# A change to a kernel

A Trainium2 kernel in raw Bass. Each change is traced through the code before it is run; then its result is given, and at the end why.

## The inputs

From the reference program:

~~~python
kernel_name = 'mk_vit_tower_postln_d1_tok_img768_r4_0e045a'
~~~

The reference program's inputs, by name, type and shape:

~~~text
x: float32 [64, 3, 224, 224]
L0_tok_W: float32 [192, 768]
L0_attn_log_slope: float32 [12]
L0_attn_Wq: float32 [192, 192]
L0_attn_Wk: float32 [192, 192]
L0_attn_Wv: float32 [192, 192]
L0_attn_Wo: float32 [192, 192]
L0_attn_Wg1: float32 [192, 16]
L0_attn_Wg2: float32 [16, 192]
L0_attn_ln_w: float32 [192]
L0_attn_ln_b: float32 [192]
L0_ffn_slots: float32 [64, 192]
L0_ffn_scale: float32 [64]
L0_ffn_fc1_weight: float32 [64, 192, 768]
L0_ffn_fc1_bias: float32 [64, 768]
L0_ffn_fc2_weight: float32 [64, 768, 192]
L0_ffn_fc2_bias: float32 [64, 192]
L0_ffn_norm_weight: float32 [192]
~~~

## The kernel

This version passes the check below. Parts that the changes do not touch are left out, as marked.

~~~python
from contextlib import ExitStack
import concourse.bass as bass
from concourse import mybir
F32 = mybir.dt.float32
F32R = mybir.dt.float32r
ALU = mybir.AluOpType
ACT = mybir.ActivationFunctionType
AX = mybir.AxisListType.X
NB, C_IN, IMG, PATCH = 64, 3, 224, 16
GRID = IMG // PATCH
TOK = GRID * GRID
T = TOK // 2
PT = 2 * TOK
NP = NB // 2
D = 192
KP = PATCH * PATCH * C_IN // 128
G = D // 2
H = 12
HD = D // H
HG = H // 2
RANK = 16
ZL, ZT = 32, 64
ZK = ZT + RANK
S = 64
F = 768
FH = F // 2
FJ = F // 128
NU = S // 2
RING = 6
TURNS, REST = NU // RING, NU % RING
# ... lines 31 to 46 stand in the diff
    comb_dram = nc.dram_tensor("comb_dram", [NP, 128, TOK], F32, kind="Internal").ap()
    y2_dram = nc.dram_tensor("y2_dram", [S, 2, NP, D], F32, kind="Internal").ap()
    y2_rows = y2_dram.rearrange("(u s) a p d -> u (s a p) d", s=2)
    out_v = out.rearrange("b t d -> (b t) d").rearrange("(p x m) d -> p m x d", x=4, m=T)
    with ExitStack() as ctx:
        def sb(name, shape):
            return ctx.enter_context(nc.sbuf_tensor(name, shape, F32))
        def sem(name):
            return ctx.enter_context(nc.semaphore(name))
        ps = ctx.enter_context(nc.psum_tensor("ps", [128, 8, BANK], F32))
        yT = sb("yT", [G, 2, S, NB])
        ident = sb("ident", [128, 128])
        b2 = sb("b2", [128, D])
        region_at = nc.sbuf_base
        assert region_at % 32 == 0, region_at
        fence = sb("fence", [128, REGION])
        def placer(at):
            at = [at]
            def place(name, shape, dtype=F32):
                size = 4
                for n in shape[1:]:
                    size *= n
                t = nc.alloc_sbuf_tensor_at(name, shape, dtype, offset=at[0])
                at[0] += -(-size // 32) * 32
                assert at[0] <= region_at + 4 * fence.shape[1], (name, at[0] - region_at)
                return t
            return place
        place = placer(region_at)
        x_sb = place("x_sb", [128, KP, PT])
        xh, xl = place("xh", [128, KP, PT], F32R), place("xl", [128, KP, PT], F32R)
        wh, wl = place("wh", [128, KP, D], F32R), place("wl", [128, KP, D], F32R)
        wqh, wql = place("wqh", [G, 2, D + RANK], F32R), place("wql", [G, 2, D + RANK], F32R)
        wkh, wkl = place("wkh", [G, 2, D], F32R), place("wkl", [G, 2, D], F32R)
# ... lines 80 to 99 stand in the diff
        dist, steps = place("dist", [T, T]), place("steps", [G, T])
        place = placer(region_at)
        w1v, w2v = [], []
        for n in range(RING):
            w1v.append(place(f"w1v{n}", [128, 2, 2, F]))
            w2v.append(place(f"w2v{n}", [128, 2, FJ, D]))
        hg = place("hg", [128, F])
        hgT = place("hgT", [128, FJ, 128])
        y2st = place("y2st", [128, 2, D])
        ybuf = place("ybuf", [G + 1, 2, 2, 2, NB])
        place = placer(region_at)
        y2r = place("y2r", [128, NP, D])
        place = placer(region_at + REST * 4 * (4 * F + 2 * FJ * D))
        cbuf, h2r = place("cbuf", [128, DEEP, TOK]), place("h2r", [T, DEEP, 4, D])
        y2b = place("y2b", [128, DEEP, D])
        res, o_sb = place("res", [T, DEEP, 4, D]), place("o_sb", [T, DEEP, 4, D])
        og = sb("og", [G, 2, PT])
        hb = sb("hb", [T, 4, D])
        t2 = sb("t2", [T, 4, D])
        tok = t2
        h2 = sb("h2", [T, 4, D])
        xn = sb("xn", [T, 4, D])
# ... lines 122 to 128 stand in the diff
        qdec = sb("qdec", [G, 2, T])
        lnw, lnb, nw = sb("lnw", [T, D]), sb("lnb", [T, D]), sb("nw", [T, D])
        slst = sb("slst", [S, 4])
        st1, mv1 = sb("st1", [T, 4, 6]), sb("mv1", [T, 4, 2])
        st2, mv2 = sb("st2", [T, 4, 6]), sb("mv2", [T, 4, 2])
        rstd1, rstd2, rr, ms = (sb(n, [T, 4]) for n in ("rstd1", "rstd2", "rr", "ms"))
        ss, nrm, invn = (sb(n, [T, 4]) for n in ("ss", "nrm", "invn"))
        expo = sb("expo", [128, 4, 4])
        ve = sb("ve", [128, 3 + DEEP, 4])
        Ls, Es, Dn = sb("Ls", [128, TOK]), sb("Es", [128, TOK]), sb("Dn", [128, TOK])
        lmx, lneg, lsum, lrec = (sb(n, [128, 1]) for n in ("lmx", "lneg", "lsum", "lrec"))
        DT = sb("DT", [T, 2, 128])
        Lc, Ec, Cn = (sb(n, [T, 4, S]) for n in ("Lc", "Ec", "Cn"))
        cmx, csum, crec = (sb(n, [T, 4]) for n in ("cmx", "csum", "crec"))
        ysb = sb("ysb", [128, D])
        warm = sb("warm", [1, 2])
        cst = sb("cst", [128, TOK])
        st3, mv3 = sb("st3", [T, DEEP, 4, 6]), sb("mv3", [T, DEEP, 4, 2])
        rstd3, nb3 = sb("rstd3", [T, DEEP, 4]), sb("nb3", [T, DEEP, 4])
        first_loaded, gst_zeroed = sem("first_loaded"), sem("gst_zeroed")
        loaded, ident_st, mask_st, dist_st = sem("loaded"), sem("ident_st"), sem("mask_st"), sem("dist_st")
        expo_st = sem("expo_st")
        zeroed, dec_exp, dec_rdy = sem("zeroed"), sem("dec_exp"), sem("dec_rdy")
        wo_halved, ones_rdy = sem("wo_halved"), sem("ones_rdy")
        sl_st, slT_mm, slT_sb = sem("sl_st"), sem("slT_mm"), sem("slT_sb")
        x_loaded = sem("x_loaded")
        hT_mm, hT_sb = sem("hT_mm"), sem("hT_sb")
# ... lines 156 to 170 stand in the diff
        pv_mm, og_sb = sem("pv_mm"), sem("og_sb")
        wo_mm = sem("wo_mm")
        mv1_rdy, rstd1_rdy = sem("mv1_rdy"), sem("rstd1_rdy")
        t1_rdy, t2_rdy = sem("t1_rdy"), sem("t2_rdy")
        mv2_rdy, rstd2_rdy = sem("mv2_rdy"), sem("rstd2_rdy")
        ms_rdy, rr_rdy = sem("ms_rdy"), sem("rr_rdy")
        ve1_rdy, ve2_rdy, ve3_rdy, ve4_rdy = (sem(n) for n in ("ve1_rdy", "ve2_rdy", "ve3_rdy", "ve4_rdy"))
        h2_rdy, xn_rdy, ss_rdy = sem("h2_rdy"), sem("xn_rdy"), sem("ss_rdy")
        nrm_rdy, invn_rdy, tok_rdy = sem("nrm_rdy"), sem("invn_rdy"), sem("tok_rdy")
        h2_stored = sem("h2_stored")
# ... lines 181 to 199 left out
        def phase1(eng, step):
# ... lines 201 to 203 left out
            with eng.Fori(3, NP - 1) as i:
                step(i, True, True, True, True, True)
            step(NP - 1, True, True, True, True, False)
            step(NP, False, True, True, True, False)
            step(NP + 1, False, False, True, True, False)
# ... lines 209 to 216 left out
        def phase3(eng, step):
            for n in range(DEEP):
                step(n, n, 0)
            with eng.Fori(1, NP // DEEP) as w:
# ... lines 221 to 226 left out
        def _(sp):
            first = [(slope[:, :], log_slope.partition_broadcast(T)), (rslope[:, :], row_slope), (wst[:, :, :], W)]
            assert len(first) == N_FIRST
            loads = [
                (wqst[:, :, 0:D], Wq), (wqst[:, :, D:D + RANK], Wg1), (wkst[:, :, :], Wk), (wv[:, :, :], Wv),
                (lnb[:, :], ln_b.partition_broadcast(T)), (wo[:, :, :], Wo), (lnw[:, :], ln_w.partition_broadcast(T)),
                (nw[:, :], norm_w.partition_broadcast(T)), (sl[:, :], slots), (slst[:, 3:4], scale),
                (b2[0:S, :], fc2b), (b2[S:128, :], fc2b),
            ] + [(gst[r:r + RANK, :], Wg2) for r in (0, ZL, ZT)]
            assert len(loads) == N_LOADS
            for dst, src in first:
                sp.dma_start(dst, src).then_inc(first_loaded, 16)
            sp.dma_start(x_sb[:, :, :], xT[0]).then_inc(x_loaded, 16)
            sp.wait_ge(gst_zeroed, 1)
            for dst, src in loads:
                sp.dma_start(dst, src).then_inc(loaded, 16)
            def load_weights(u, n):
                sp.dma_start(w1v[n][0:G + 1], fc1[u]).then_inc(w_loaded[n], 16)
                sp.dma_start(w2v[n][:, :, :, :], fc2[u]).then_inc(w_loaded[n], 16)
            def store_h2(j):
                sp.wait_ge(h2_rdy, 4 * j + 4)
                sp.dma_start(h2_dram[j], h2[:, :, :]).then_inc(h2_stored, 16)
            def store_comb(j):
                sp.wait_ge(cb_sb, j + 1)
                sp.dma_start(comb_dram[j], cst[:, :]).then_inc(comb_stored, 16)
            def load_x(i):
                sp.wait_ge(xl_rdy, KP * i)
                sp.dma_start(x_sb[:, :, :], xT[i]).then_inc(x_loaded, 16)
            load_x(1)
            def step(i, c, d):
                if c:
                    store_h2(i - 1)
                load_x(i + 2)
# ... lines 260 to 265 stand in the diff
            store_h2(NP - 3)
# ... lines 267 to 285 stand in the diff
                sp.dma_start(cbuf[:, n], comb_dram[p]).then_inc(cbuf_loaded[n], 16)
            def load_h2(p, n):
                sp.dma_start(h2r[:, n], h2_dram[p]).then_inc(h2r_loaded[n], 16)
            def slot_step(u, n, more):
                sp.wait_ge(y2st_rdy, u + 1)
                sp.dma_start(y2_rows[u], y2st[:, n % 2, :]).then_inc(y2_stored[n % 2], 16)
                if more:
                    load_weights(u + RING, n)
            with sp.Fori(0, TURNS - 1) as v:
# ... lines 295 to 298 left out
            sp.wait_ge(h2_stored, 16 * NP)
            sp.wait_ge(comb_stored, 16 * NP)
# ... lines 301 to 305 left out
            for par in range(2):
                sp.wait_ge(y2_stored[par], 16 * NU // 2)
            for n in range(DEEP):
                c = slice(n * NP // DEEP, (n + 1) * NP // DEEP)
                for a in range(2):
                    sp.dma_start(y2r[64 * a:64 * a + 64, c, :], y2_dram[:, a, c, :]).then_inc(y2r_loaded[n], 16)
            with sp.Fori(0, NP // DEEP - 1) as w:
                for n in range(DEEP):
                    p = DEEP * w + n
                    sp.wait_ge(cmb_mm, p + 1)
                    load_comb(p + DEEP, n)
                    sp.wait_ge(res_rdy, p + 1)
                    load_h2(p + DEEP, n)
            for n in range(DEEP):
                sp.wait_ge(out_stored[n], 16 * (NP // DEEP))
        @block.gpsimd
        def _(pool):
# ... lines 323 to 333 left out
            pool.wait_ge(mask_st, 1)
            pool.affine_select(out=mask[:, :], in_=mask[:, :], compare_op=ALU.is_ge, fill=0.0, base=0,
                               pattern=[[-HD, HG]], channel_multiplier=1).then_inc(mask_st, 1)
            pool.wait_ge(mask_st, 2)
            pool.affine_select(out=mask[:, :], in_=mask[:, :], compare_op=ALU.is_ge, fill=0.0, base=HD - 1,
                               pattern=[[HD, HG]], channel_multiplier=-1).then_inc(mask_st, 1)
            pool.wait_ge(dist_st, 3)
            pool.tensor_scalar(dist[:, :], dist[:, :], 0.0, None, ALU.max).then_inc(dist_st, 1)
            def split_x(i, chunks):
                for k in chunks:
                    pool.wait_ge(xh_rdy, 2 * i + k // (KP // 2) + 1)
                    pool.tensor_tensor(xl[:, k], x_sb[:, k], xh[:, k].bitcast(F32), ALU.subtract)\
                        .then_inc(xl_rdy, 1)
            split_x(0, range(KP))
            pool.wait_ge(dec_exp, H)
            pool.affine_select(out=dec[:, :, :], in_=dec[:, :, :], compare_op=ALU.is_ge, fill=0.0, base=0,
                               pattern=[[0, H], [1, T]], channel_multiplier=-1).then_inc(dec_rdy, 1)
            pool.wait_ge(sl_st, 1)
            pool.wait_ge(expo_st, 4)
            pool.tensor_tensor(slst[:, 1:2], slst[:, 0:1], expo[0:S, 1, 0:1], ALU.pow).then_inc(sl_st, 1)
            pool.wait_ge(sl_st, 2)
            pool.tensor_scalar(slst[:, 1:2], slst[:, 1:2], EPS, None, ALU.max).then_inc(sl_st, 1)
            def step(i, a, c, d, d_before, more):
                if c:
                    first_norm(i - 1)
                if d and not a:
                    dispatch_shift(i - 2)
# ... lines 361 to 384 stand in the diff
                    second_norm(i - 1)
                if d and a:
                    dispatch_shift(i - 2)
                if c:
                    square_norm(i - 1)
                if d and a:
                    dispatch_weights(i - 2)
                if more:
                    split_x(i + 1, range(KP // 2))
                if d and a:
                    combine_weights(i - 2)
                if more:
# ... lines 397 to 405 stand in the diff
                    pool.wait_ge(mv1_rdy, 4 * j + 2 * x + 2)
                    pool.tensor_tensor(ve[0:T, 0, c], mv1[:, c, 1], expo[0:T, 3, c], ALU.add).then_inc(ve1_rdy, 1)
                    pool.wait_ge(ve1_rdy, 2 * j + x + 1)
                    pool.tensor_tensor(rstd1[:, c], ve[0:T, 0, c], expo[0:T, 0, c], ALU.pow).then_inc(rstd1_rdy, 1)
            def second_norm(j):
                pool.wait_ge(mv2_rdy, 4 * j + 4)
                pool.tensor_tensor(ve[0:T, 1], mv2[:, :, 1], expo[0:T, 3], ALU.add).then_inc(ve2_rdy, 1)
                pool.wait_ge(ve2_rdy, j + 1)
                pool.tensor_tensor(rstd2[:, :], ve[0:T, 1], expo[0:T, 0], ALU.pow).then_inc(rstd2_rdy, 1)
            def square_norm(j):
                pool.wait_ge(rstd2_rdy, j + 1)
                pool.tensor_tensor(ms[:, :], mv2[:, :, 1], rstd2[:, :], ALU.mult).then_inc(ms_rdy, 1)
                pool.wait_ge(ms_rdy, 2 * j + 1)
                pool.tensor_tensor(ms[:, :], ms[:, :], rstd2[:, :], ALU.mult).then_inc(ms_rdy, 1)
# ... lines 420 to 423 left out
            def tokens(j):
# ... lines 425 to 427 left out
                for t in range(4):
                    pool.tensor_tensor(tok[0:T, t], xn[0:T, t], invn[:, t:t + 1].to_broadcast([T, D]), ALU.mult)\
                        .then_inc(tok_rdy, 1)
            def dispatch_shift(j):
                pool.wait_ge(lmx_rdy, j + 1)
                pool.tensor_tensor(lneg[:, :], lmx[:, :], expo[:, 2, 0:1], ALU.mult).then_inc(lneg_rdy, 1)
            def dispatch_weights(j):
                pool.wait_ge(lrec_rdy, j + 1)
                pool.tensor_tensor(Dn[:, :], Es[:, :], lrec[:, 0:1].to_broadcast([128, TOK]), ALU.mult).then_inc(Dn_rdy, 1)
            def combine_weights(j):
                pool.wait_ge(crec_rdy, j + 1)
                pool.tensor_tensor(Cn[:, :, :], Ec[:, :, :], crec[:, :].unsqueeze(2).to_broadcast([T, 4, S]),
                                   ALU.mult).then_inc(Cn_rdy, 1)
            phase1(pool, step)
            pool.wait_ge(yT_sb, 2 * NP)
            def slot_step(u, n, v):
                if not (isinstance(u, int) and u < 2):
                    pool.wait_ge(fc1_mm, u - 1)
                src = yT[:, :, :, :].rearrange("p k (u s) b -> p k u s b", s=2)
                pool.tensor_copy(ybuf[0:G, n % 2], src[:, :, u]).then_inc(ybuf_rdy, 1)
# ... lines 448 to 460 left out
            with pool.Fori(0, NP // DEEP - 1) as w:
# ... lines 462 to 465 left out
                    bias(p + DEEP, n)
            for n in range(DEEP):
                out_rstd(NP - DEEP + n, n)
        @block.scalar
        def _(act):
            act.wait_ge(first_loaded, 16 * N_FIRST)
            act.wait_ge(dist_st, 4)
            for h in range(H):
                act.activation(dec[:, h, :], dist[:, :], ACT.Exp, scale=slope[:, h:h + 1]).then_inc(dec_exp, 1)
# ... lines 475 to 481 stand in the diff
            def round_x(i, k):
                act.wait_ge(x_loaded, 16 * i + 16)
                c = slice(k * KP // 2, (k + 1) * KP // 2)
                act.activation(xh[:, c], x_sb[:, c], ACT.Copy).then_inc(xh_rdy, 1)
            for k in range(2):
                round_x(0, k)
            def step(i, a, c, d, d_before, more):
                if a:
                    act.wait_ge(hT_mm, 2 * i + 1)
                    act.activation(hT[:, 0], ps[0:G, 0, 0:PT], ACT.Copy).then_inc(hT_sb, 1)
                    act.wait_ge(hT_sb, 2 * i + 1)
                    act.activation(hTh[:, 0], hT[:, 0], ACT.Copy).then_inc(hTh_rdy, 1)
                if d:
                    act.wait_ge(tokT_mm, i - 1)
                    act.activation(tokT[:, :, :], ps[0:G, 5:7, 0:PT], ACT.Copy).then_inc(tokT_sb, 1)
                if a:
                    act.wait_ge(hT_mm, 2 * i + 2)
                    act.activation(hT[:, 1], ps[0:G, 1, 0:PT], ACT.Copy).then_inc(hT_sb, 1)
                    act.wait_ge(hT_sb, 2 * i + 2)
                    act.activation(hTh[:, 1], hT[:, 1], ACT.Copy).then_inc(hTh_rdy, 1)
                    use_table(ACT.Silu)
# ... lines 503 to 528 stand in the diff
                if more:
                    round_x(i + 1, 0)
                if a:
                    if c:
                        act.wait_ge(og_sb, 2 * i)
                    for g in range(2):
                        act.wait_ge(g_mm, 2 * i + g + 1)
                        act.activation(gt[:, g], ps[0:G, g, 0:PT], ACT.Tanh, scale=0.5).then_inc(g_sb, 1)
                if d:
                    use_table(ACT.Exp)
# ... lines 539 to 550 left out
            def dispatch(j, d_before):
                act.wait_ge(dt_mm, j + 1)
                act.activation(DT[:, :, :], ps[0:T, 1, 0:256].rearrange("p (c s) -> p c s", c=2),
                               ACT.Copy).then_inc(DT_sb, 1)
                act.wait_ge(y_mm, j + 1)
                act.activation(ysb[:, :], ps[:, 7, 0:D], ACT.Copy).then_inc(y_sb, 1)
                if d_before:
                    act.wait_ge(comb_stored, 16 * j)
                act.wait_ge(cb_mm, j + 1)
                act.activation(cst[:, :], ps[:, 4, 0:TOK], ACT.Copy).then_inc(cb_sb, 1)
                act.wait_ge(yT_mm, j + 1)
                for k in range(2):
# ... lines 563 to 572 stand in the diff
                act.activation(hg[:, :].rearrange("p (x f) -> p x f", x=2), ps[:, 0:2, 0:FH], ACT.Gelu)\
                    .then_inc(gelu_rdy, 1)
            phase2(act, slot_step)
            def out_step(p, n, w):
                act.wait_ge(nb3_rdy, p + 1)
                act.wait_ge(rstd3_rdy, p + 1)
                if not at_start(w):
                    act.wait_ge(out_stored[n], 16 * w)
                for t in range(4):
                    act.activation(o_sb[:, n, t], res[:, n, t], ACT.Identity,
                                   bias=nb3[:, n, t:t + 1], scale=rstd3[:, n, t:t + 1]).then_inc(o_rdy, 1)
                act.wait_ge(o_rdy, 4 * p + 4)
                act.dma_start(out_v[p], o_sb[:, n]).then_inc(out_stored[n], 16)
            phase3(act, out_step)
        @block.vector
        def _(dve):
            dve.memset(ident[:, :], 0.0).then_inc(ident_st, 1)
            dve.memset(mask[:, :], 1.0).then_inc(mask_st, 1)
            for n, e in enumerate((-0.5, 0.5, -1.0, EPS)):
                dve.memset(expo[:, n], e).then_inc(expo_st, 1)
            dve.memset(gst[:, :], 0.0).then_inc(gst_zeroed, 1)
            dve.memset(warm[:, :], 0.0).then_inc(zeroed, 1)
# ... lines 595 to 600 stand in the diff
            dve.tensor_tensor(wl[:, :, :], wst[:, :, :], wh[:, :, :].bitcast(F32), ALU.subtract).then_inc(w_split, 1)
            dve.wait_ge(loaded, 16 * N_LOADS)
            dve.tensor_copy(wqh[:, :, :], wqst[:, :, :]).then_inc(w_split, 1)
            dve.tensor_copy(wkh[:, :, :], wkst[:, :, :]).then_inc(w_split, 1)
            dve.tensor_copy(gw[:, :], gst[:, :]).then_inc(w_split, 1)
            dve.wait_ge(w_split, 5)
            dve.tensor_tensor(wql[:, :, :], wqst[:, :, :], wqh[:, :, :].bitcast(F32), ALU.subtract).then_inc(w_split, 1)
            dve.tensor_tensor(wkl[:, :, :], wkst[:, :, :], wkh[:, :, :].bitcast(F32), ALU.subtract).then_inc(w_split, 1)
            low = slice(ZT, ZK)
            dve.tensor_tensor(gw[low, :], gst[low, :], gw[low, :].bitcast(F32), ALU.subtract).then_inc(w_split, 1)
            dve.tensor_scalar(wo[0:G], wo[0:G], 0.5, None, ALU.mult).then_inc(wo_halved, 1)
            dve.tensor_tensor_reduce(out=slq[:, :], in0=sl[:, :], in1=sl[:, :], scale=1.0, scalar=0.0,
                                     op0=ALU.mult, op1=ALU.add, accum_out=slst[:, 0:1]).then_inc(sl_st, 1)
            dve.wait_ge(sl_st, 3)
            dve.reciprocal(slst[:, 2:3], slst[:, 1:2]).then_inc(sl_st, 1)
            dve.wait_ge(sl_st, 4)
            dve.tensor_scalar(slq[:, :], sl[:, :], slst[:, 2:3], slst[:, 3:4], ALU.mult, ALU.mult)\
                .then_inc(sl_st, 1)
# ... lines 619 to 621 left out
            dve.wait_ge(mask_st, 3)
# ... lines 623 to 628 left out
            def first_norm(j, x, d):
# ... lines 630 to 635 left out
                for t in (2 * x, 2 * x + 1):
                    dve.wait_ge(mv1_rdy, 4 * j + t + 1)
                    dve.scalar_tensor_tensor(t2[0:T, t], ps[0:T, 2 + x, (t % 2) * D:(t % 2) * D + D],
                                             mv1[:, t, 0:1], lnw[:, :], ALU.subtract, ALU.mult)\
                        .then_inc(t1_rdy, 1)
            def residual(j, x):
                dve.wait_ge(rstd1_rdy, 2 * j + x + 1)
                for t in (2 * x, 2 * x + 1):
                    dve.wait_ge(t1_rdy, 4 * j + t + 1)
                    dve.scalar_tensor_tensor(t2[0:T, t], t2[0:T, t], rstd1[:, t:t + 1], hb[0:T, t],
                                             ALU.mult, ALU.add).then_inc(t2_rdy, 1)
# ... lines 647 to 653 left out
            def second_norm(j):
# ... lines 655 to 658 left out
                for t in range(4):
                    dve.tensor_scalar(h2[0:T, t], t2[0:T, t], mv2[:, t, 0:1], rstd2[:, t:t + 1],
                                      ALU.subtract, ALU.mult).then_inc(h2_rdy, 1)
            def slot_tokens(j, d):
                dve.wait_ge(rr_rdy, j + 1)
                if d:
                    dve.wait_ge(y_mm, j)
                for t in range(4):
                    dve.wait_ge(h2_rdy, 4 * j + t + 1)
                    dve.scalar_tensor_tensor(xn[0:T, t], h2[0:T, t], rr[:, t:t + 1], nw[:, :],
                                             ALU.mult, ALU.mult).then_inc(xn_rdy, 1)
                for t in range(4):
                    dve.wait_ge(xn_rdy, 4 * j + t + 1)
                    dve.tensor_tensor_reduce(out=tok[0:T, t], in0=xn[0:T, t], in1=xn[0:T, t], scale=1.0,
                                             scalar=0.0, op0=ALU.mult, op1=ALU.add,
# ... lines 674 to 698 stand in the diff
                dve.scalar_tensor_tensor(og[:, g], gt[:, g], 1.0, ps[0:G, 5 + g, 0:PT],
                                         ALU.add, ALU.mult).then_inc(og_sb, 1)
            def maxima(j):
                dve.wait_ge(Ls_rdy, j + 1)
                dve.reduce_max(lmx[:, :], Ls[:, :], AX).then_inc(lmx_rdy, 1)
                dve.wait_ge(lt_mm, j + 1)
                lt = ps[0:T, 7, 256:512].rearrange("p (x s) -> p x s", s=S)
                dve.reduce_max(cmx[:, :], lt, AX).then_inc(cmx_rdy, 1)
                dve.wait_ge(cmx_rdy, j + 1)
                dve.tensor_tensor(Lc[:, :, :], lt, cmx[:, :].unsqueeze(2).to_broadcast([T, 4, S]),
                                  ALU.subtract).then_inc(Lc_rdy, 1)
            def sums(j):
# ... lines 711 to 713 left out
                dve.reduce_sum(csum[:, :], Ec[:, :, :], AX).then_inc(csum_rdy, 1)
                dve.wait_ge(csum_rdy, j + 1)
                dve.reciprocal(crec[:, :], csum[:, :]).then_inc(crec_rdy, 1)
            def low_h(i, g):
                dve.wait_ge(hTh_rdy, 2 * i + g + 1)
                dve.tensor_tensor(hTl[:, g], hT[:, g], hTh[:, g].bitcast(F32), ALU.subtract).then_inc(hTl_rdy, 1)
            def step(i, a, c, d, d_before, more):
# ... lines 721 to 733 left out
                        sums(i - 2)
                    residual_statistics(i - 1, 0)
                    if not a:
                        residual_statistics(i - 1, 1)
                if a:
                    low_h(i, 1)
                    if c:
                        first_norm(i - 1, 1, d)
                    dve.wait_ge(q_mm, 2 * i + 2)
# ... lines 743 to 751 stand in the diff
                    dve.tensor_tensor(hb[:, :, :].rearrange("p (x t) d -> p x t d", x=2),
# ... lines 753 to 769 stand in the diff
                                      mask[:, :].unsqueeze(1).unsqueeze(3).to_broadcast([G, 4, HG, HD]),
# ... lines 771 to 777 stand in the diff
                    decay(i, 2)
                if d and a:
                    sums(i - 2)
                if c:
                    second_norm(i - 1)
                if a:
                    decay(i, 3)
                    gated(i, 0)
                if c:
# ... lines 787 to 790 left out
            dve.wait_ge(yT_mm, NP)
# ... lines 792 to 819 left out
            def shift(p, n):
                dve.wait_ge(rstd3_rdy, p + 1)
                dve.scalar_tensor_tensor(nb3[:, n], mv3[:, n, :, 0], -1.0, rstd3[:, n],
                                         ALU.mult, ALU.mult).then_inc(nb3_rdy, 1)
            phase3(dve, out_step)
            shift(NP - 1, DEEP - 1)
        @block.tensor
        def _(pe):
            pe.wait_ge(w_split, 2)
            def product(out, hi, lo, x_hi, x_lo, start, stop):
                pe.matmul(out, hi, x_lo, start=start, stop=False)
                pe.matmul(out, lo, x_hi, start=False, stop=False)
                return pe.matmul(out, hi, x_hi, start=False, stop=stop)
            def project(i, g, hi, lo, done, more=0):
                for k in range(2):
                    pe.wait_ge(hTl_rdy, 2 * i + k + 1)
                    c = slice(g * G, (g + 1) * G + more)
                    mm = product(ps[0:G + more, g, 0:PT], hi[:, k, c], lo[:, k, c], hTh[:, k], hTl[:, k],
                                 k == 0, k == 1)
                mm.then_inc(done, 1)
            def gate(i):
                pe.wait_ge(k_sb, 2 * i + 2)
                pe.wait_ge(zh_rdy, 2 * i + 2)
                pe.wait_ge(zl_rdy, i + 1)
                for g in range(2):
                    pe.matmul(ps[0:G, g, 0:PT], gw[:, g * G:(g + 1) * G], zs[:, :], start=True, stop=True)\
                        .then_inc(g_mm, 1)
            def slots_turned():
                pe.wait_ge(ident_st, 2)
                pe.wait_ge(sl_st, 5)
# ... lines 850 to 859 left out
            def embed(i, g, c):
                if c:
                    pe.wait_ge(g_sb, 2 * i - 1 + g)
                for k in range(KP):
                    if g == 0:
                        pe.wait_ge(xl_rdy, KP * i + k + 1)
                    c = slice(g * G, (g + 1) * G)
                    mm = product(ps[0:G, g, 0:PT], wh[:, k, c], wl[:, k, c], xh[:, k], xl[:, k],
                                 k == 0, k == KP - 1)
# ... lines 869 to 895 stand in the diff
                for a in range(2):
                    for g in range(2):
                        mm = pe.transpose(ps[0:T, 5, a * D + g * G:a * D + (g + 1) * G],
                                          kT[:, g, a * TOK:a * TOK + T], ident[0:G, 0:G])
                mm.then_inc(kt_mm, 1)
            def states(i):
                pe.wait_ge(kts_rdy, i + 1)
                pe.wait_ge(v_sb, 2 * i + 2)
                for g, a in ORDER:
                    v = vpad[:, 2 * a].rearrange("p (j q d) -> p j q d", q=4, d=HD)
                    mm = pe.matmul(ps[0:G, 6, (2 * g + a) * G:(2 * g + a + 1) * G]
                                   .rearrange("p (j q d) -> p j q d", q=2, d=HD),
                                   kts[:, a, g * G:(g + 1) * G], v[:, 3 * g:3 * g + 3, 0:4:3, :],
                                   start=True, stop=True)
                mm.then_inc(s_mm, 1)
            def values(i, k):
# ... lines 912 to 918 stand in the diff
                    for odd in range(2):
# ... lines 920 to 926 stand in the diff
                            mm = pe.matmul(out[b], state[:, 2 * g + a, 32 * b:32 * b + 32], qd[:, g, a],
                                           start=False, stop=True)
                mm.then_inc(pv_mm, 1)
            def slot_inputs_turned(j):
                pe.wait_ge(y_sb, j + 1)
                for k in range(2):
                    mm = pe.transpose(ps[0:G, 7, 128 * k:128 * k + 128], ysb[:, k * G:(k + 1) * G], ident[:, :])
                mm.then_inc(yT_mm, 1)
            def combine_turned(j):
# ... lines 936 to 946 left out
            def logits(j):
                pe.wait_ge(tokT_sb, j + 1)
                for k in range(2):
                    for a in range(2):
                        mm = pe.matmul(ps[64 * a:64 * a + 64, 7, 0:TOK], slT[:, k, :],
                                       tokT[0:G, k, a * TOK:(a + 1) * TOK], start=(k == 0), stop=(k == 1))
# ... lines 953 to 971 left out
            def step(i, a, c, d, d_before, more):
# ... lines 973 to 984 left out
                if a:
# ... lines 986 to 1001 left out
                    project(i, 1, wqh, wql, q_mm, more=RANK)
                    for g in range(2):
                        pe.wait_ge(q_sb, 2 * i + g + 1)
                        if g == 1:
                            pe.wait_ge(z_sb, i + 1)
                        project(i, g, wkh, wkl, k_mm)
                    for t in range(4):
# ... lines 1009 to 1014 left out
                        for k in range(2):
                            mm = pe.matmul(ps[0:T, 4 + 3 * (t // 2), (t % 2) * D:(t % 2) * D + D],
                                           hT[:, k, t * T:(t + 1) * T], wv[:, k], start=(k == 0), stop=(k == 1))
# ... lines 1018 to 1021 left out
                if d:
                    if a:
                        pe.wait_ge(v_sb, 2 * i + 2)
# ... lines 1025 to 1054 left out
            pe.wait_ge(cb_sb, NP)
# ... lines 1056 to 1103 left out
def kernel(**inputs):
# ... lines 1105 to 1108 left out
    x = g["x"].reshape(NP, 2, C_IN, GRID, PATCH, GRID, PATCH).transpose(0, 4, 6, 2, 1, 3, 5)
    arrays = {
        "xT": x.reshape(NP, KP, 128, PT).transpose(0, 2, 1, 3),
        "W": g["L0_tok_W"].T.reshape(KP, 128, D).transpose(1, 0, 2),
# ... lines 1113 to 1116 left out
        "Wg1": g["L0_attn_Wg1"].reshape(2, G, RANK).transpose(1, 0, 2),
# ... lines 1118 to 1123 left out
        "scale": g["L0_ffn_scale"].reshape(S, 1),
# ... lines 1125 to 1137 left out
    out = nc.dram_tensor("out", [NB, TOK, D], F32, kind="ExternalOutput").ap()
# ... lines 1139 to 1141 left out
~~~

## The check

Each version is built for the chip and then run in the instruction-level simulator with its race detector on. The run must end, and the outputs must be finite and agree with the reference within bounds. A version can fail by a data race, a semaphore race, a deadlock, NaN or inf, wrong values, a read of memory that it has not written, or a refusal by the build. The simulator fills memory that was never written with NaN and refuses most reads of bytes that still belong to an earlier tile.

## Change 1, to the kernel above

~~~diff
--- before.py
+++ after.py
@@ -31,16 +31,12 @@
 assert RING % 2 == 0 and REST % 2 == 0
 DEEP = 4
 REGION = 36240
-QM_AT = 4 * (3 * KP * PT + 2 * KP * D + 2 * 2 * (2 * D + RANK) + 9 * 2 * PT)
+STAGE_AT = 4 * 24640
 BANK = 512
 EPS = 1e-5
 ORDER = [(0, 0), (0, 1), (1, 0), (1, 1)]
-UH = HG // 2
-LOW = 2
-EARLY = (3, 2)
-UNIT = [(0, 0), (UH, 0), (0, 1), (UH, 1)]
-UNITS = len(UNIT)
-SC_BANKS = 3
+PAIRS = HG // 2
+SC_AT = 2
 def vit_tower(nc, xT, W, Wq, Wk, Wv, Wo, Wg1, Wg2, log_slope, row_slope, ln_w, ln_b, slots, scale, fc1, fc2, fc2b,
               norm_w, out):
     h2_dram = nc.dram_tensor("h2_dram", [NP, T, 4, D], F32, kind="Internal").ap()
@@ -80,20 +76,17 @@
         hT = place("hT", [G, 2, PT])
         hTh, hTl = place("hTh", [G, 2, PT], F32R), place("hTl", [G, 2, PT], F32R)
         kT = place("kT", [G, 2, PT])
-        kh, kl = place("kh", [G, 2, PT], F32R), place("kl", [G, 2, PT], F32R)
-        qT, ql = place("qT", [G, 2, PT]), place("ql", [G, 2, PT])
-        qh = place("qh", [G, 2, PT], F32R)
-        qmh, qml = place("qmh", [G, 2, HG, PT], F32R), place("qml", [G, 2, HG, PT], F32R)
-        qd = place("qd", [G, 2, 2, T])
+        qm = place("qm", [G, 2, 2, PT])
+        zt, zs, gw = place("zt", [RANK, PT]), place("zs", [ZK, PT], F32R), place("gw", [ZK, D], F32R)
+        kts = place("kts", [T, 2, D])
+        wv = place("wv", [G, 2, D])
+        qs, qd = place("qs", [G, 2, 2, T]), place("qd", [G, 2, 2, T])
+        state = place("state", [G, 4, G])
         vpad = place("vpad", [T, 4, H * 32])
         dec = place("dec", [T, H, T])
         gt = place("gt", [G, 2, PT])
-        zt, zs, gw = place("zt", [RANK, PT]), place("zs", [ZK, PT], F32R), place("gw", [ZK, D], F32R)
-        kts = place("kts", [T, 2, D])
-        state = place("state", [G, 4, G])
-        wv = place("wv", [G, 2, D])
-        p_sb = place("p_sb", [T, 2, UNITS, UH * T])
-        place = placer(region_at + QM_AT)
+        p_sb = place("p_sb", [T, 2, 2, HG * T])
+        place = placer(region_at + STAGE_AT)
         wst = place("wst", [128, KP, D])
         wqst, wkst, gst = place("wqst", [G, 2, D + RANK]), place("wkst", [G, 2, D]), place("gst", [ZK, D])
         sl, slq = place("sl", [S, D]), place("slq", [S, D])
@@ -122,7 +115,7 @@
         tokT = sb("tokT", [G, 2, PT])
         wo = sb("wo", [G, 2, D])
         slT = sb("slT", [G, 2, S])
-        mask = sb("mask", [G, HG])
+        mask, parity = sb("mask", [G, HG]), sb("parity", [G, 2])
         slope, rslope = sb("slope", [T, H]), sb("rslope", [G, 2])
         left = sb("left", [T, 1])
         kdec = sb("kdec", [T, H])
@@ -156,15 +149,12 @@
         xh_rdy, xl_rdy = sem("xh_rdy"), sem("xl_rdy")
         hTh_rdy, hTl_rdy = sem("hTh_rdy"), sem("hTl_rdy")
         k_mm, k_sb = sem("k_mm"), sem("k_sb")
-        kh_rdy, kl_rdy = sem("kh_rdy"), sem("kl_rdy")
-        qh_rdy, ql_rdy, qd_rdy = sem("qh_rdy"), sem("ql_rdy"), sem("qd_rdy")
+        qd_rdy, parity_rdy = sem("qd_rdy"), sem("parity_rdy")
         kt_mm, kts_rdy, s_mm, s_sb = sem("kt_mm"), sem("kts_rdy"), sem("s_mm"), sem("s_sb")
         w_split, tables = sem("w_split"), sem("tables")
         z_sb, zh_rdy, zl_rdy = sem("z_sb"), sem("zh_rdy"), sem("zl_rdy")
         g_mm, g_sb = sem("g_mm"), sem("g_sb")
         q_mm, q_sb = sem("q_mm"), sem("q_sb")
-        qmh_rdy, dqmh_rdy = sem("qmh_rdy"), sem("dqmh_rdy")
-        qml_rdy, qml1_rdy = sem("qml_rdy"), sem("qml1_rdy")
         v_mm, v_sb = sem("v_mm"), sem("v_sb")
         ht_mm, hb_sb = sem("ht_mm"), sem("hb_sb")
         sc_mm, p_rdy = sem("sc_mm"), sem("p_rdy")
@@ -260,6 +250,8 @@
                 if d:
                     store_comb(i - 2)
             step(0, False, False)
+            sp.wait_ge(k_mm, 2)
+            load_weights(5, 5)
             step(1, True, False)
             with sp.Fori(2, NP - 2) as i:
                 step(i, True, True)
@@ -267,19 +259,17 @@
             store_comb(NP - 4)
             sp.wait_ge(hT_mm, 2 * NP)
             load_weights(0, 0)
-            sp.wait_ge(g_mm, 2 * NP)
+            sp.wait_ge(k_mm, 2 * NP)
             load_weights(1, 1)
             store_h2(NP - 2)
-            sp.wait_ge(sc_mm, 4 * UNITS * NP)
+            sp.wait_ge(sc_mm, 4 * NP)
             load_weights(2, 2)
             store_comb(NP - 3)
-            sp.wait_ge(qd_rdy, 2 * NP)
-            load_weights(3, 3)
-            load_weights(4, 4)
             store_comb(NP - 2)
             sp.wait_ge(pv_mm, 4 * NP)
+            load_weights(4, 4)
             sp.wait_ge(og_sb, 2 * NP)
-            load_weights(5, 5)
+            load_weights(3, 3)
             store_h2(NP - 1)
             store_comb(NP - 1)
             def load_comb(p, n):
@@ -361,24 +351,17 @@
                     dispatch_weights(i - 2)
                     combine_weights(i - 2)
                 if a:
-                    for g in range(2):
-                        pool.wait_ge(qh_rdy, 2 * i + g + 1)
-                        pool.tensor_tensor(ql[:, g], qT[:, g], qh[:, g].bitcast(F32), ALU.subtract)\
-                            .then_inc(ql_rdy, 1)
-                    low_keys(i, 0)
-                    pool.wait_ge(ql_rdy, 2 * i + 2)
-                    for m in range(LOW, HG):
-                        pool.tensor_tensor(qml[:, 1, m], ql[:, 1], mask[:, m:m + 1].to_broadcast([G, PT]), ALU.mult)\
-                            .then_inc(qml1_rdy, 1)
-                    low_keys(i, 1)
-                    pool.wait_ge(kl_rdy, 2 * i + 2)
+                    if c:
+                        pool.wait_ge(rstd1_rdy, 2 * i)
+                    else:
+                        pool.wait_ge(sl_st, 3)
                     pool.wait_ge(zh_rdy, 2 * i + 1)
                     pool.tensor_tensor(zs[ZL:ZL + RANK, :], zt[:, :], zs[0:RANK, :].bitcast(F32), ALU.subtract)\
                         .then_inc(zl_rdy, 1)
                     pool.wait_ge(zl_rdy, i + 1)
                     for g in range(2):
                         pool.wait_ge(q_sb, 2 * i + g + 1)
-                        pool.tensor_tensor(qd[:, g], qT[:, g].rearrange("p (a c m) -> p a c m", a=2, c=2)[:, :, 1],
+                        pool.tensor_tensor(qd[:, g], qs[:, g],
                                            qdec[:, g].unsqueeze(1).to_broadcast([G, 2, T]), ALU.mult)\
                             .then_inc(qd_rdy, 1)
                 if c:
@@ -397,9 +380,6 @@
                     split_x(i + 1, range(KP // 2, KP))
                 if c:
                     tokens(i - 1)
-            def low_keys(i, g):
-                pool.wait_ge(kh_rdy, 2 * i + g + 1)
-                pool.tensor_tensor(kl[:, g], kT[:, g], kh[:, g].bitcast(F32), ALU.subtract).then_inc(kl_rdy, 1)
             def first_norm(j):
                 for x in range(2):
                     c = slice(2 * x, 2 * x + 2)
@@ -475,7 +455,7 @@
             act.activation(kdec[:, :], slope[:, :], ACT.Exp, scale=left[:, 0:1]).then_inc(tables, 1)
             for g in range(2):
                 act.activation(qdec[:, g], steps[:, :], ACT.Exp, scale=rslope[:, g:g + 1]).then_inc(tables, 1)
-            act.wait_ge(mask_st, 3)
+            act.wait_ge(parity_rdy, 2)
             act.wait_ge(zeroed, 2)
             def use_table(func):
                 act.activation(warm[:, 1:2], warm[:, 0:1], func)
@@ -503,26 +483,21 @@
                 if a:
                     for g in range(2):
                         act.wait_ge(q_mm, 2 * i + g + 1)
-                        act.activation(qT[:, g], ps[0:G, g, 0:PT], ACT.Silu).then_inc(q_sb, 1)
-                    act.wait_ge(q_sb, 2 * i + 2)
-                    for g in range(2):
-                        act.activation(qh[:, g], qT[:, g], ACT.Copy).then_inc(qh_rdy, 1)
+                        act.activation(qm[:, g, 0], ps[0:G, g, 0:PT], ACT.Silu, scale=parity[:, 0:1])
+                        act.activation(qm[:, g, 1], ps[0:G, g, 0:PT], ACT.Silu, scale=parity[:, 1:2])
+                        second = ps[0:G, g, 0:PT].rearrange("p (a c m) -> p a c m", a=2, c=2)[:, :, 1]
+                        act.activation(qs[:, g], second, ACT.Silu).then_inc(q_sb, 1)
                     for g in range(2):
                         act.wait_ge(k_mm, 2 * i + g + 1)
                         act.activation(kT[:, g], ps[0:G, g, 0:PT], ACT.Silu).then_inc(k_sb, 1)
-                    act.wait_ge(k_sb, 2 * i + 2)
-                    act.activation(kh[:, 0], kT[:, 0], ACT.Copy).then_inc(kh_rdy, 1)
-                    masked_queries(0, range(EARLY[0], HG))
                     for g in range(2):
                         act.wait_ge(v_mm, 2 * i + g + 1)
                         dst = vpad[:, 2 * g:2 * g + 2].rearrange("p t (j q d) -> p (t j) q d", q=4, d=HD)
                         src = ps[0:T, 4 + 3 * g, 0:2 * D].rearrange("p (j q d) -> p j q d", q=2, d=HD)
                         act.activation(dst[:, :, 0:4:3, :], src, ACT.Silu).then_inc(v_sb, 1)
-                    act.activation(kh[:, 1], kT[:, 1], ACT.Copy).then_inc(kh_rdy, 1)
                     act.wait_ge(z_sb, i + 1)
                     for row in (0, ZT):
                         act.activation(zs[row:row + RANK, :], zt[:, :], ACT.Copy).then_inc(zh_rdy, 1)
-                    masked_queries(1, range(EARLY[1], HG))
                 if d:
                     act.wait_ge(lg_mm, i - 1)
                     act.activation(Ls[:, :], ps[:, 7, 0:TOK], ACT.Copy).then_inc(Ls_rdy, 1)
@@ -563,10 +538,6 @@
                     dst = yT[0:G, k].rearrange("x s (a p) -> x a s p", a=2)[:, :, :, j]
                     src = ps[0:G, 7, 128 * k:128 * k + 128].rearrange("x (a s) -> x a s", a=2)
                     act.activation(dst, src, ACT.Copy).then_inc(yT_sb, 1)
-            def masked_queries(g, heads):
-                for m in heads:
-                    last = act.activation(qmh[:, g, m], qT[:, g], ACT.Identity, scale=mask[:, m:m + 1])
-                last.then_inc(qmh_rdy, 1)
             phase1(act, step)
             def slot_step(u, n, v):
                 act.wait_ge(fc1_mm, u + 1)
@@ -595,6 +566,9 @@
             dve.memset(vpad[:, :, :], 0.0).then_inc(zeroed, 1)
             dve.wait_ge(zeroed, 2)
             dve.tensor_copy(zs[:, :].rearrange("p (a n) -> p a n", a=2), vpad[0:ZK, 0:2, 0:TOK]).then_inc(zeroed, 1)
+            dve.wait_ge(mask_st, 3)
+            for b in range(2):
+                dve.reduce_sum(parity[:, b:b + 1], mask[:, b:HG:2], AX).then_inc(parity_rdy, 1)
             dve.wait_ge(first_loaded, 16 * N_FIRST)
             dve.tensor_copy(wh[:, :, :], wst[:, :, :]).then_inc(w_split, 1)
             dve.wait_ge(w_split, 1)
@@ -674,25 +648,16 @@
                                              accum_out=ss[:, t:t + 1]).then_inc(ss_rdy, 1)
                 dve.wait_ge(ss_rdy, 4 * j + 4)
                 dve.tensor_scalar(nrm[:, :], ss[:, :], EPS * EPS, None, ALU.max).then_inc(nrm_rdy, 1)
-            def decay(i, k, units=range(UNITS)):
+            def decay(i, k):
                 g, a = ORDER[k]
                 if k >= 2:
                     dve.wait_ge(pv_mm, 4 * i + k - 1)
-                for u in units:
-                    h0 = UNIT[u][0]
-                    dve.wait_ge(sc_mm, 4 * UNITS * i + UNITS * k + u + 1)
-                    src = ps[0:T, 2 + (UNITS * k + u) % SC_BANKS, 0:UH * T].rearrange("p (h n) -> p h n", h=UH)
-                    dst = p_sb[:, k % 2, u].rearrange("p (h n) -> p h n", h=UH)
-                    dve.tensor_tensor(dst, src, dec[:, g * HG + h0:g * HG + h0 + UH], ALU.mult).then_inc(p_rdy, 1)
-            def early_queries(i, g):
-                dve.wait_ge(qh_rdy, 2 * i + g + 1)
-                for m in range(EARLY[g]):
-                    last = dve.tensor_scalar(qmh[:, g, m], qh[:, g].bitcast(F32), mask[:, m:m + 1], None, ALU.mult)
-                last.then_inc(dqmh_rdy, 1)
-            def masked_queries(g, heads):
-                for m in heads:
-                    last = dve.tensor_scalar(qml[:, g, m], ql[:, g], mask[:, m:m + 1], None, ALU.mult)
-                last.then_inc(qml_rdy, 1)
+                dve.wait_ge(sc_mm, 4 * i + k + 1)
+                src = ps[0:T, SC_AT:SC_AT + PAIRS, 0:PT].rearrange("p r (c n) -> p r c n", c=2)
+                dst = p_sb[:, k % 2].rearrange("p c (r n) -> p r c n", r=PAIRS)
+                rate = dec[:, g * HG:(g + 1) * HG].rearrange("p (r b) n -> p r (b n)", b=2)
+                dve.tensor_tensor(dst, src, rate.unsqueeze(2).to_broadcast([T, PAIRS, 2, TOK]), ALU.mult)\
+                    .then_inc(p_rdy, 1)
             def gated(i, g):
                 dve.wait_ge(pv_mm, 4 * i + 2 * g + 2)
                 dve.wait_ge(g_sb, 2 * i + g + 1)
@@ -743,9 +708,6 @@
                     dve.tensor_copy(zt[:, :], ps[G:G + RANK, 1, 0:PT]).then_inc(z_sb, 1)
                     if c:
                         residual(i - 1, 1)
-                    early_queries(i, 0)
-                    dve.wait_ge(ql_rdy, 2 * i + 1)
-                    masked_queries(0, range(HG))
                     if c:
                         dve.wait_ge(t2_rdy, 4 * i)
                     dve.wait_ge(ht_mm, i + 1)
@@ -753,17 +715,13 @@
                                       ps[0:T, 5:7, 0:2 * D].rearrange("p x (t d) -> p x t d", t=2),
                                       lnb[:, :].unsqueeze(1).unsqueeze(1).to_broadcast([T, 2, 2, D]), ALU.add)\
                         .then_inc(hb_sb, 1)
-                    decay(i, 0, range(2))
-                    early_queries(i, 1)
+                    decay(i, 0)
                     dve.wait_ge(kt_mm, i + 1)
                     dve.tensor_tensor(kts[:, :, :].rearrange("p a (h d) -> p a h d", h=H),
                                       ps[0:T, 5, 0:2 * D].rearrange("p (a h d) -> p a h d", a=2, h=H),
                                       kdec[:, :].unsqueeze(1).unsqueeze(3).to_broadcast([T, 2, H, HD]),
                                       ALU.mult).then_inc(kts_rdy, 1)
-                    dve.wait_ge(ql_rdy, 2 * i + 2)
-                    masked_queries(1, range(LOW))
-                    decay(i, 0, range(2, UNITS))
-                    decay(i, 1, range(2))
+                    decay(i, 1)
                     dve.wait_ge(s_mm, i + 1)
                     dve.tensor_tensor(state[:, :, :].rearrange("p x (h d) -> p x h d", h=HG),
                                       ps[0:G, 6, 0:4 * G].rearrange("p (x h d) -> p x h d", x=4, h=HG),
@@ -771,7 +729,6 @@
                                       ALU.mult).then_inc(s_sb, 1)
                     if c:
                         residual_statistics(i - 1, 1)
-                    decay(i, 1, range(2, UNITS))
                 if d and a:
                     maxima(i - 2)
                 if a:
@@ -869,27 +826,20 @@
                 mm.then_inc(hT_mm, 1)
             def scores(i, k, c):
                 g, a = ORDER[k]
-                if k % 2 == 0:
-                    pe.wait_ge(kl_rdy, 2 * i + g + 1)
-                    pe.wait_ge(qmh_rdy, 2 * i + g + 1)
-                    pe.wait_ge(dqmh_rdy, 2 * i + g + 1)
-                    if g == 1:
-                        pe.wait_ge(qml1_rdy, (HG - LOW) * (i + 1))
-                    pe.wait_ge(qml_rdy, 2 * i + g + 1)
-                for u, (h0, mt) in enumerate(UNIT):
-                    unit = UNITS * k + u
-                    if unit >= SC_BANKS:
-                        pe.wait_ge(p_rdy, 4 * UNITS * i + unit - SC_BANKS + 1)
-                    elif unit < 2:
-                        if c:
-                            pe.wait_ge(t1_rdy, 4 * i)
-                    else:
-                        pe.wait_ge(v_sb, 2 * i + 1)
+                if k == 0:
+                    pe.wait_ge(k_sb, 2 * i + 2)
+                    pe.wait_ge(v_sb, 2 * i + 1)
+                    if c:
+                        pe.wait_ge(t1_rdy, 4 * i)
+                else:
+                    pe.wait_ge(p_rdy, 4 * i + k)
+                for mt in range(2):
                     n = slice(a * TOK + mt * T, a * TOK + mt * T + T)
-                    h = slice(h0, h0 + UH)
-                    product(ps[0:T, 2 + unit % SC_BANKS, 0:UH * T].rearrange("p (h n) -> p h n", h=UH),
-                            kh[:, g, n], kl[:, g, n], qmh[:, g, h, n], qml[:, g, h, n],
-                            True, True).then_inc(sc_mm, 1)
+                    for r in range(PAIRS):
+                        rows = slice(32 * r, 32 * r + 32)
+                        mm = pe.matmul(ps[0:T, SC_AT + r, mt * TOK:(mt + 1) * TOK].rearrange("p (b n) -> p b n", b=2),
+                                       kT[rows, g, n], qm[rows, g, :, n], start=True, stop=True)
+                mm.then_inc(sc_mm, 1)
             def keys_turned(i):
                 pe.wait_ge(k_sb, 2 * i + 2)
                 pe.wait_ge(hb_sb, i + 1)
@@ -912,7 +862,7 @@
                 g, a = ORDER[k]
                 pe.wait_ge(s_sb, i + 1)
                 pe.wait_ge(qd_rdy, 2 * i + g + 1)
-                pe.wait_ge(p_rdy, 4 * UNITS * i + UNITS * (k + 1))
+                pe.wait_ge(p_rdy, 4 * i + k + 1)
                 for mt in range(2):
                     out = [ps[32 * b:32 * b + 32, 5 + g, a * TOK + mt * T:a * TOK + mt * T + T]
                            for b in range(HG // 2)]
@@ -920,7 +870,7 @@
                         for b in range(HG // 2):
                             h = 2 * b + odd
                             mm = pe.matmul(out[b], vpad[:, 2 * a + mt, 32 * (g * HG + h):32 * (g * HG + h) + 32],
-                                           p_sb[:, k % 2, 2 * mt + h // UH, (h % UH) * T:(h % UH + 1) * T],
+                                           p_sb[:, k % 2, mt, h * T:(h + 1) * T],
                                            start=(odd == 0), stop=(odd == 1 and mt == 0))
                     if mt == 1:
                         for b in range(HG // 2):
~~~

### Trace

1. Hunks in order.
 - Constants: `STAGE_AT`, `PAIRS = 3`, `SC_AT = 2` replace the unit scheme.
 - Region layout: the split q/k buffers go; `qm`, `qs` and a new order come in; `p_sb` becomes [T,2,2,588].
 - `parity` tile, `parity_rdy`; eight semaphores dropped.
 - SP: slot 5 is loaded after step 0 on `k_mm` 2; the late loads have new waits and order.
 - Pool: split work dropped, a self-wait added, `qd` reads `qs`.
 - ACT: three Silu per g, no masked copies.
 - DVE: parity sums; one decay per k over banks 2 to 4.
 - PE: `scores` is six row-tiled fp32 matmuls; waits count 4 per image.

2. Layout in floats (T=98, PT=392, G=96). x_sb/xh/xl end at 7056, wh/wl 9360, wqh/wql 10192, wkh/wkl 10960, hT 11744, hTh/hTl 13312, kT 14096, qm 15664, zt 16056, zs 16448, gw 16640, kts 17024, wv 17408, qs 17800, qd 18192, state 18576, vpad 20112, dec 21288, gt 22072, p_sb 24424. All sizes are multiples of 8 floats, so no padding appears. Staging starts at 24640, clear of p_sb. wst ends at 25792, wqst 26208, wkst 26592, gst 26784, sl 26976, slq 27168, dist 27272, steps 27376. REGION is 36240, so the assert holds.

3. Ring slots are 3072+2304 = 5376 floats. Slot 0 is 0–5376, 1 to 10752, 2 to 16128, 3 to 21504, 4 to 26880, 5 to 32256. Slots 0 and 1 cover x, xh, xl, wh, wl, wq and most of wk. `hT_mm` 2·NP and `k_mm` 2·NP end their readers, because PE matmuls complete in program order and the last k product follows the q products.

4. Slot 5 loaded early overlaps the tail of sl, slq, dist and steps. Are their readers finished at `k_mm` 2? ACT reads dist and steps in its preamble, before the `q_sb` that PE waits for before the k products; ACT is a strict FIFO. DVE reads sl before `low_h` of step 0, whose `hTl_rdy` those products need. PE reads slq in `slots_turned`; its call site is left out. If it stands before step 0, PE order closes it. After step 0 nothing else of phase 1 lies above 27376.

5. Slot 2 overlaps the tail of wkl, hT, hTh, hTl, kT, qm, zt and the first 72 floats of zs. The wait is `sc_mm` 4·NP. kT's other reader, `keys_turned`, is before it: `scores(i,2)` needs `p_rdy` 4i+2, `decay(i,1)` follows the kts write, and that waits `kt_mm`. zs is read by `gate`; whether `gate` is called before `scores(i,3)` stands in lines left out. This stays an open point.

6. Slot 4 is 21504–26880 and gt is 21288–22072. Does the load after `sp.wait_ge(pv_mm, 4 * NP)` overwrite gt while `gated(NP-1, g)` reads it? `pv_mm` alone does not order it, and `og_sb` is waited only afterwards. However `store_comb(NP - 2)` comes first and waits `cb_sb` NP-1. That increment comes from `dispatch(NP-2)`, in step NP, where i-2 = NP-2. Its inputs come through `dispatch_weights(NP-2)` and `combine_weights(NP-2)`, waiting on DVE's `lrec_rdy` and `crec_rdy` in step NP, after the `gated` calls of step NP-1 on the same queue. On Pool, too, `first_norm(NP-1)` stands before them and waits `mv1_rdy` for image NP-1, whose wo product consumes og. So the gt reads have ended before the load. Slot 3 additionally waits `og_sb`, which covers dec, vpad, qd, state, gw and gt.

7. Parity. mask[p,m] is 1 where p//16 = m, so the sum over `mask[:, b:HG:2]` is 1 exactly for heads of parity b. DVE now waits `mask_st` 3 early; the printed Pool selects need only `mask_st` 1 and 2, the first from a DVE memset before this point. Lines 323 to 333 are left out. ACT waits `parity_rdy` 2 before its first Silu.

8. ACT queries. `Silu(parity*x)` gives 0 on masked rows and Silu(x) on the others. The two qm writes have no increment, but `q_sb` and `k_sb` come from later ACT instructions and ScalarE is FIFO. The k products overwrite bank g only after `q_sb`, the third read. Rewriting qm at i+1 follows `q_mm` of i+1, which is later on PE than the scores of i. `qs` is [G,2,98] from chunk c=1, the shape `qd` takes; it is consumed through `qd_rdy` by `values(i)` before that.

9. Pool. `rstd1_rdy` 2i is reached by Pool's own `first_norm(i-1)`: two per image, 2(i-1)+2. At i=0, `sl_st` 3 is Pool's own third count. `zh_rdy` 2i+1 still orders zt and the row-0 copy. No wait on a removed semaphore remains in printed code.

10. Scores shapes. kT[rows,g,n] is 32×98 and qm[rows,g,:,n] is 32×2×98, giving 98×196 in bank 2+r at mt·196; the last column is 392 of 512. Do different row tiles meet in one bank? The Trainium skill on PSUM says different row tiles may not share a bank at one time; here r fixes both row tile and bank, and mt=0 and 1 of one bank share the row tile. The second `start=True` clears only bits, and nothing accumulates there. Rows 32r hold heads 2r and 2r+1, so b picks the head.

11. Decay. src is [T,3,2,196], dst `p c (r n)` matches with strides 196 and 588, and rate is [T,3,196] broadcast over c. Position in `p_sb[:, k%2, mt]` is (2r+b)·98 = h·T, what `values` reads. One operand is PSUM, which VectorE allows.

12. Bank guards. `scores(i,0)` waits t1 (4i) for banks 2 and 3 and `v_sb` 2i+1 for bank 4; k≥1 waits `p_rdy` 4i+k, meaning decay k-1 has read all three. First trip: k=1 waits 1. Image 5, k=3 waits 23. Last image, k=3: 127 of 128. p_sb half k%2 is reused after `pv_mm` 4i+k-1, so values k-2.

13. Deadlock. The call order on PE is left out but unchanged. The old counts force it: old unit 5 needed a decay placed after kts, so `keys_turned` precedes `scores(1)`; old unit 9 needed one after `s_mm`, so `states` precedes `scores(2)`; old unit 11 needed `pv_mm` 4i+1 and unit 15 `pv_mm` 4i+2, so `values(0)` precedes `scores(2)` and `values(1)` precedes `scores(3)`. With that order each new wait is met: decay 0 needs scores 0, which needs `v_sb` from ACT after k; ACT waits there on nothing from DVE's decay except z, earlier on DVE. SP's `k_mm` 2 needs nothing SP issues later.

14. Weighing. Values and banks agree, and counts close. The riskiest new access is the slot 4 load over gt, closed by `store_comb(NP - 2)`. What remains possible is an unordered load over zs in slot 2 or slq in slot 5, both resting on unprinted call sites. The forecast is a pass, with a data race as the main alternative.

Verdict before the run: it passes the check (chance of passing: 76 in 100).

### Result

The version passed the check. It also gave the right result on a Trainium2 chip.

## Why change 1 passed

A near version failed with a data race:

~~~text
RaceCondition: Serialization hazard (Pool instruction with Q7 core 2 writing SBUF partitions 32-47 then Pool instruction with Q7 core 0 writing SBUF partitions 32-47): the earlier instruction is Pool instruction #34 and engine Pool is only synchronized with Pool instructions through #33 when the current instruction issues; two Q7 cores both reading, or both writing, the same 16 SBUF partitions at the same time can corrupt data and hang the Pool engine (seen on trn2 hardware). Make the Pool engine wait for the earlier instruction's completion before it issues the current one.
Earlier instruction:
[cut]
~~~

From that version to this one:

~~~diff
--- before.py
+++ after.py
@@ -352,4 +352,8 @@
                     combine_weights(i - 2)
                 if a:
+                    if c:
+                        pool.wait_ge(rstd1_rdy, 2 * i)
+                    else:
+                        pool.wait_ge(sl_st, 3)
                     pool.wait_ge(zh_rdy, 2 * i + 1)
                     pool.tensor_tensor(zs[ZL:ZL + RANK, :], zt[:, :], zs[0:RANK, :].bitcast(F32), ALU.subtract)\
~~~

The easiest place to break is Pool's write `zs[ZL:ZL+RANK, :]`. Its output starts at partition 32, so Q7 core 0 writes 32-47. A Pool instruction whose output starts at partition 0 and reaches partitions 32-47 has core 2 writing those same partitions. The GPSIMD page states that consecutive Pool instructions are no barrier between cores. The message extends this to two writes of the same 16 partitions and gives the deciding rule: Pool must wait for the earlier completion.

In the old kernel `pool.wait_ge(kl_rdy, 2 * i + 2)`, just before, supplied that wait; the last Pool instruction there was `low_keys(i, 1)`. The change removes both. Pool's predecessor then becomes `rstd1` in `first_norm(i - 1)`, or, in step 0, the `ALU.max` into `slst[:, 1:2]` on 64 partitions.

The new lines wait for exactly these: `rstd1_rdy` 2i is 2(i-1)+2, and `sl_st` 3 is the max's own increment. `zh_rdy` counts ACT copies. It does not count either write, and no printed wait behind it requires the second `rstd1` pow: DVE's `residual(i - 1, 1)` waits for that pow only after the `z_sb` copy. The step-0 max is different, because DVE's `dve.wait_ge(sl_st, 3)` stands before the `z_sb` copy that the ACT copies wait for.

The near version lacks only those lines. Its message, instruction #34 with Pool synchronized through #33, fits a write whose Pool predecessor had already been waited for. The second pow of `first_norm(i - 1)`, after its `ve1_rdy` wait, has that form. This version also ran right on a chip.

The trace in hindsight. Step 9 comes nearest: it shows that `rstd1_rdy` 2i and `sl_st` 3 are reached, but treats them only as counts that can be met and never asks which Pool write they hold back. The two-core hazard on partitions 32-47, the real risk, goes unnamed; step 14 puts the slot 4 load over gt first.

Steps 4, 5 and 7 rested partly on left-out lines (`slots_turned`, `gate`, the early Pool code), and step 6 on the unprinted part of `sums`. The check found no race over zs, slq or gt, so the doubts left in step 14 did not materialise.

To carry over. When a removed Pool block also takes away a wait on Pool's own completion, check whether the next Pool instruction starts at a different partition from the one now before it, and whether a wait still covers the 16-partition groups that both write.
